# A change to a kernel

A Trainium2 kernel in Tile for eight cores. Each change is traced through the code before it is run; then its result is given, and at the end why.

## The inputs

From the reference program:

~~~python
kernel_name = 'mk_prb_d1_jaxref_r8_8b841f'
~~~

The reference program's inputs, by name, type and shape, before any split over the cores:

~~~text
L0_attn_x: bfloat16 [4, 1024, 128]
L0_attn_W_in: bfloat16 [128, 128]
L0_attn_Kx: bfloat16 [64, 1, 3]
L0_attn_Kz: bfloat16 [64, 1, 3]
L0_attn_W_xproj: bfloat16 [24, 64]
L0_attn_W_dt: bfloat16 [64, 8]
L0_attn_b_dt: bfloat16 [64]
L0_attn_A_log: bfloat16 [64, 8]
L0_attn_D: bfloat16 [64]
L0_attn_W_out: bfloat16 [128, 128]
L0_ffn_w12: bfloat16 [8, 512, 128]
L0_ffn_w3: bfloat16 [8, 128, 256]
L0_ffn_gate_w: bfloat16 [8, 128]
~~~

## The kernel

This version passes the check below.

~~~python
import ml_dtypes
import numpy as np
import concourse.bass as bass
from concourse import mybir
from concourse.libnrt import PhysicalAddress
from concourse.replica_groups import get_dma_mask_from_physical, logical_to_physical_core_id
A = mybir.ActivationFunctionType
OP = mybir.AluOpType
BF = mybir.dt.bfloat16
F32 = mybir.dt.float32
ALL = ("core_a", "core_b", "hbm")
LNEXP = "natural_log_exp_and_others"
SILU = "silu_and_others"
def input_shard_spec():
    return {
        "L0_attn_x": (("core_a", "core_b"), None, None),
        "L0_attn_W_dt": ("hbm", None),
        "L0_attn_b_dt": ("hbm",),
        "L0_attn_A_log": ("hbm", None),
        "L0_ffn_w12": (ALL, None, None),
        "L0_ffn_w3": (ALL, None, None),
    }
def _phys(arm, rank):
    return logical_to_physical_core_id(arm.logical - arm.logical % 8 + rank)
def _mask(arm, src, dst):
    return get_dma_mask_from_physical(_phys(arm, src), _phys(arm, dst))
def _consts():
    c = np.zeros((128, 128 + 64 + 256 + 256), np.float32)
    c[:, :128] = np.eye(128)
    for k in range(2):
        for p in range(128):
            c[p, 128 + 32 * k + 16 * k + p // 8] = -1.0
        for h in range(2):
            for ch in range(16):
                c[32 * h + 16 * k + ch, 192 + 128 * k + 8 * ch:192 + 128 * k + 8 * ch + 8] = 1.0
    c[:, 576:] = 1.0
    for h in range(2):
        for s in range(8):
            c[32 * h + s, 448 + s:576:8] = 1.0
    return c.astype(ml_dtypes.bfloat16)
ON_POOL = (3, 4, 5, 6, 7, 8, 9)
PRE = 4
POOL_GATES = (3, 4, 5, 6, 7)
def kernel(tc, ins, outs):
    nc = tc.nc
    E = mybir.EngineType
    x = ins["L0_attn_x"]
    out = outs[0]
    cscratch = nc.dram_tensor("cscratch", [64, 512], BF)
    cdram = nc.inline_tensor(_consts(), name="consts")
    with (
        tc.sbuf_pool(name="sb", bufs=1) as sb,
        tc.psum_pool(name="ps", bufs=1) as ps,
        tc.manual_schedule(engines={E.PE, E.Activation, E.DVE, E.Pool, E.SP}),
    ):
        def T(shape, dt, name):
            return sb.tile(shape, dt, name=name)
        def P(tag, shape, dt, name):
            return ps.tile(shape, dt, name=name, tag=tag, bufs={"m": 1, "h1": 2, "h2": 3, "po": 2}[tag])
        X = T([128, 4, 2, 128], BF, "X")
        Xo = T([128, 2, 2, 128], BF, "Xo")
        w12n = T([128, 2, 2, 128], BF, "w12n")
        w3n = T([128, 256], BF, "w3n")
        cst = T([128, 704], BF, "cst")
        win = T([128, 128], BF, "win")
        kk = T([128, 3], BF, "kk")
        wx0 = T([24, 64], BF, "wx0")
        al = T([128, 2], BF, "al")
        bdt = T([64, 1], BF, "bdt")
        wdtn = T([32, 8], BF, "wdtn")
        won = T([128, 128], BF, "won")
        dcb = T([128, 1], BF, "dcb")
        gwn = T([8, 128], BF, "gwn")
        ident = cst[:, :128]
        def xsrc(h):
            return x[0, 512 * h:512 * h + 512, :].rearrange("(b p j) d -> p b j d", p=128, j=2)
        nc.sync.dma_start(out=X[:, 0:2], in_=xsrc(0))
        nc.scalar.dma_start(out=X[:, 2:4], in_=xsrc(1))
        nc.sync.dma_start(out=w12n[:], in_=ins["L0_ffn_w12"][0].rearrange("(g p j) d -> p g j d", g=2, j=2))
        nc.scalar.dma_start(out=cst[:], in_=cdram[:])
        nc.sync.dma_start(out=w3n[:], in_=ins["L0_ffn_w3"][0])
        nc.scalar.dma_start(out=win[:], in_=ins["L0_attn_W_in"][:, :])
        nc.gpsimd.dma_start(out=kk[0:64, :], in_=ins["L0_attn_Kx"][:, 0, :])
        nc.gpsimd.dma_start(out=kk[64:128, :], in_=ins["L0_attn_Kz"][:, 0, :])
        nc.scalar.dma_start(out=wx0[:], in_=ins["L0_attn_W_xproj"][:, :])
        nc.gpsimd.dma_start(out=al[:], in_=ins["L0_attn_A_log"][:, :].flatten().rearrange("(k p) -> p k", k=2))
        nc.gpsimd.dma_start(out=gwn[:], in_=ins["L0_ffn_gate_w"][:, :])
        nc.gpsimd.dma_start(out=wdtn[:], in_=ins["L0_attn_W_dt"][:, :])
        pid = nc.partition_id(engines=[E.SP, E.DVE])
        half = pid % 2
        nc.sync.dma_start(
            out=Xo[:],
            in_=x[0, bass.ds(half * 512, 512), :].rearrange("(b p j) d -> p b j d", p=128, j=2),
        )
        nc.sync.dma_start(out=won[:], in_=ins["L0_attn_W_out"][:, :])
        nc.gpsimd.memset(dcb[:], 1.0)
        for h in range(2):
            nc.gpsimd.dma_start(out=bdt[32 * h:32 * h + 32, :], in_=ins["L0_attn_b_dt"][:].unsqueeze(1))
        nc.gpsimd.dma_start(out=dcb[0:64, :], in_=ins["L0_attn_D"][:].unsqueeze(1))
        nc.scalar.preload_act_table_set(LNEXP)
        eps = T([128, 1], F32, "eps")
        nc.vector.memset(eps[:], 1e-5)
        xnT = T([128, 1026], BF, "xnT")
        nc.vector.memset(xnT[:, 0:1], 0.0)
        nc.vector.memset(xnT[:, 1025:1026], 0.0)
        zeros = T([128, 512], BF, "zeros")
        nc.vector.memset(zeros[:], 0.0)
        def warm(dst, n):
            for _ in range(n):
                nc.tensor.matmul(dst, lhsT=zeros[:, :dst.shape[0]], rhs=zeros[:, :dst.shape[1]], start=True, stop=True,
                                 skip_group_check=True)
        wall = T([128, 8, 768], BF, "wall")
        ysend = T([32, 1024], BF, "ysend")
        yall = T([32, 2, 8, 512], BF, "yall")
        res = [T([128, 256], BF, f"res{b}") for b in range(2)]
        rall = [T([128, 8, 256], BF, f"rall{b}") for b in range(2)]
        with tc.collective(replica_groups=[list(range(8))],
                           shared_outs=[wall[:], yall[:], rall[0][:], rall[1][:]], sems=5) as cc:
            s_w, s_y0, s_y1, s_0, s_1 = cc.sems
            pwm = P("h2", [128, 512], F32, "pwm")
            warm(pwm[:], 5)
            pe1 = P("po", [128, 6, 128], BF, "pe1")
            for g in range(2):
                for j in range(2):
                    nc.tensor.transpose(pe1[:, 2 * g + j, :], w12n[:, g, j, :], ident)
            for j in range(2):
                nc.tensor.transpose(pe1[:, 4 + j, :], w3n[:, j::2], ident)
            warm(pwm[:], 2)
            st = T([128, 8, 6], F32, "st")
            rstd = T([128, 8], F32, "rstd")
            nb = T([128, 8], F32, "nb")
            m2 = T([128, 8], F32, "m2")
            d1 = T([128, 8], F32, "d1")
            q1 = T([128, 8], F32, "q1")
            lv = T([128, 8], F32, "lv")
            xn = T([128, 8, 128], BF, "xn")
            Xv = X[:].rearrange("p b j d -> p (b j) d")
            for i in range(8):
                nc.vector.bn_stats(st[:, i, :], Xv[:, i, :])
            nc.vector.tensor_tensor(d1[:], st[:, :, 1], st[:, :, 4], op=OP.subtract)
            nc.vector.tensor_tensor(q1[:], st[:, :, 2], st[:, :, 5], op=OP.add)
            nc.vector.tensor_tensor(d1[:], d1[:], d1[:], op=OP.mult)
            nc.vector.scalar_tensor_tensor(q1[:], d1[:], 32.0, q1[:], op0=OP.mult, op1=OP.add)
            nc.vector.tensor_tensor(m2[:], st[:, :, 1], st[:, :, 4], op=OP.add)
            a_abs = T([128, 2], F32, "a_abs")
            nc.scalar.activation(a_abs[:], al[:], A.Abs)
            a_e = T([128, 2], F32, "a_e")
            nc.scalar.activation(a_e[:], a_abs[:], A.Exp, scale=-1.0)
            a_l = T([128, 2], F32, "a_l")
            nc.scalar.activation(a_l[:], a_e[:], A.Ln, bias=1.0)
            nc.scalar.activation(lv[:], q1[:], A.Ln, scale=1.0 / 128, bias=eps[:])
            nc.scalar.activation(rstd[:], lv[:], A.Exp, scale=-0.5)
            wsend = T([128, 768], BF, "wsend")
            nc.scalar.activation(wsend[:], pe1[:].rearrange("p a b -> p (a b)"), A.Copy)
            inc = cc.remote_dma_broadcast_einops(wall[:], wsend[:], remote_sem=s_w, repeat="R p f -> S p R f")
            cc.wait_inc(s_w, inc, acquire=[wall[:]])
            nc.scalar.preload_act_table_set(SILU)
            wxr = T([24, 2, 2, 32], BF, "wxr")
            nc.vector.tensor_copy(wxr[:, :, 0, :], wx0[:, bass.ds(half * 32, 32)].unsqueeze(1).to_broadcast([24, 2, 32]))
            nc.vector.tensor_copy(wxr[:, :, 1, :], wx0[:, bass.ds(32 - half * 32, 32)].unsqueeze(1).to_broadcast([24, 2, 32]))
            pxw = P("m", [128, 24], BF, "pxw")
            nc.tensor.transpose(pxw[:], wxr[:].rearrange("r a b c -> r (a b c)"), cst[0:24, 0:24])
            pdt = P("h2", [8, 32], BF, "pdt")
            nc.tensor.transpose(pdt[:], wdtn[:], cst[0:32, 0:32])
            pgw = P("h2", [128, 8], BF, "pgw")
            nc.tensor.transpose(pgw[:], gwn[:], cst[0:8, 0:8])
            kf = T([128, 3], F32, "kf")
            nc.vector.tensor_copy(kf[:], kk[:])
            wk = T([128, 3, 128], BF, "wk")
            for k in range(3):
                nc.vector.tensor_scalar(wk[:, k, :], win[:], kf[:, k:k + 1], None, op0=OP.mult)
            nc.vector.scalar_tensor_tensor(nb[:], m2[:], -0.5, rstd[:], op0=OP.mult, op1=OP.mult)
            pw = P("po", [128, 3, 128], BF, "pw")
            for k in range(3):
                nc.tensor.transpose(pw[:, k, :], wk[:, k, :], ident)
            pr = P("h2", [128, 4, 128], BF, "pr")
            for i in range(4):
                nc.tensor.transpose(pr[:, i, :], Xo[:, i // 2, i % 2, :], ident)
            px = [P("h1", [128, 4, 128], BF, f"px{h}") for h in range(2)]
            wkR = T([128, 3, 64], BF, "wkR")
            wkT = T([128, 3, 128], BF, "wkT")
            def norm(eng, i):
                eng.tensor_scalar(xn[:, i, :], Xv[:, i, :], rstd[:, i:i + 1], nb[:, i:i + 1], op0=OP.mult, op1=OP.add)
            for i in (3, 7):
                norm(nc.gpsimd, i)
            for i in (0, 1, 2):
                norm(nc.vector, i)
            gwT = T([128, 8], BF, "gwT")
            nc.vector.tensor_copy(gwT[:], pgw[:])
            nc.vector.tensor_copy(wkR[:, :, 0:32], pw[:, :, bass.ds(half * 32, 32)])
            for i in (4, 5, 6):
                norm(nc.vector, i)
            nc.vector.tensor_copy(wkR[:, :, 32:64], pw[:, :, bass.ds(32 - half * 32, 32)])
            for i in range(8):
                nc.tensor.transpose(px[i // 4][:, i % 4, :], xn[:, i, :], ident)
            wdtT = T([8, 32], BF, "wdtT")
            nc.vector.tensor_copy(wdtT[:], pdt[:])
            wbc = T([128, 2, 16], BF, "wbc")
            nc.vector.tensor_copy(wbc[:], pxw[:, 8:24].unsqueeze(1).to_broadcast([128, 2, 16]))
            def xnT_out(h):
                return xnT[:, 1 + 512 * h:513 + 512 * h].rearrange("q (b p j) -> q b j p", b=2, j=2)
            nc.scalar.activation(xnT_out(0), px[0][:].rearrange("q (b j) p -> q b j p", b=2), A.Copy)
            xr = T([128, 4, 128], BF, "xr")
            nc.scalar.activation(xr[:], pr[:], A.Copy)
            nc.vector.tensor_copy(xnT_out(1), px[1][:].rearrange("q (b j) p -> q b j p", b=2))
            nc.scalar.activation(wkT[:], pw[:], A.Copy)
            bdf = T([64, 1], F32, "bdf")
            nc.gpsimd.tensor_copy(bdf[:], bdt[:])
            dcf = T([128, 1], F32, "dcf")
            nc.gpsimd.tensor_copy(dcf[:], dcb[:])
            pg = P("h2", [128, 5, 8], F32, "pg")
            nc.tensor.matmul(pg[:, 4, :], lhsT=cst[:, 576:704], rhs=gwT[:], start=True, stop=False, skip_group_check=True)
            pc = P("h1", [128, 512], F32, "pc")
            warm(pc[:], 3)
            for i in range(4):
                nc.tensor.matmul(pg[:, i, :], lhsT=xr[:, i, :], rhs=gwT[:], start=False, stop=(i == 3), skip_group_check=True)
            rsto = T([128, 4], F32, "rsto")
            nc.vector.tensor_copy(rsto[:], rstd[:, bass.ds(half * 4, 4)])
            mo = T([128, 4], F32, "mo")
            nc.vector.tensor_copy(mo[:], m2[:, bass.ds(half * 4, 4)])
            xnTo = T([128, 514], BF, "xnTo")
            nc.vector.tensor_copy(xnTo[:], xnT[:, bass.ds(half * 512, 514)])
            cor = T([128, 4, 8], F32, "cor")
            nc.vector.tensor_tensor(cor[:], pg[:, 4:5, :].to_broadcast([128, 4, 8]), mo[:].unsqueeze(2).to_broadcast([128, 4, 8]), op=OP.mult)
            sc = T([128, 4, 8], F32, "sc")
            nc.vector.scalar_tensor_tensor(sc[:], cor[:], -0.5, pg[:, 0:4, :], op0=OP.mult, op1=OP.add)
            top = T([128, 4, 8], F32, "top")
            for i in range(4):
                nc.vector.max(top[:, i, :], sc[:, i, :])
            mid = T([128, 4], F32, "mid")
            nc.vector.tensor_tensor(mid[:], top[:, :, 0], top[:, :, 1], op=OP.add)
            mk = T([128, 4, 8], F32, "mk")
            nc.vector.tensor_tensor(mk[:], sc[:], top[:, :, 1:2].to_broadcast([128, 4, 8]), op=OP.is_ge)
            th = T([128, 4, 8], F32, "th")
            nc.vector.scalar_tensor_tensor(th[:], mid[:].unsqueeze(2).to_broadcast([128, 4, 8]), -0.5, sc[:],
                                           op0=OP.mult, op1=OP.add)
            nc.vector.tensor_tensor(th[:], th[:], rsto[:].unsqueeze(2).to_broadcast([128, 4, 8]), op=OP.mult)
            for h in range(2):
                for k in range(3):
                    nc.tensor.matmul(pc[64 * h:64 * h + 64, :], lhsT=wkR[:, k, :], rhs=xnT[:, 512 * h + k:512 * h + k + 512],
                                     start=(k == 0), stop=(k == 2))
            xb = T([128, 512], BF, "xb")
            nc.scalar.activation(xb[:], pc[:], A.Silu)
            xe = T([128, 2, 1024], BF, "xe")
            for h in range(2):
                for k in range(2):
                    nc.sync.dma_start(
                        out=xe[:, k, 512 * h:512 * h + 512],
                        in_=xb[64 * h + 16 * k:64 * h + 16 * k + 16, :].unsqueeze(1).to_broadcast([16, 8, 512]))
            pmd = P("m", [128, 32], F32, "pmd")
            nc.tensor.matmul(pmd[:], lhsT=wxr[0:8].rearrange("r a b c -> r (a b c)"), rhs=wdtT[:], start=True, stop=True)
            wdt = T([128, 32], BF, "wdt")
            nc.vector.tensor_copy(wdt[:], pmd[:])
            nc.scalar.activation(th[:], th[:], A.Tanh)
            xF = T([128, 2, 2, 128], BF, "xF")
            nc.vector.tensor_copy(xF[:], xnTo[:, 1:513].rearrange("q (b p j) -> q b j p", b=2, j=2))
            gt = T([128, 4, 8], BF, "gt")
            nc.vector.scalar_tensor_tensor(gt[:], th[:], 1.0, mk[:], op0=OP.add, op1=OP.mult)
            pbc = P("po", [64, 512], F32, "pbc")
            warm(pbc[:], 2)
            for h in range(2):
                nc.tensor.matmul(pbc[32 * h:32 * h + 32, :], lhsT=wbc[64 * h:64 * h + 64].rearrange("q r n -> q (r n)"),
                                 rhs=xb[64 * h:64 * h + 64, :], start=True, stop=True)
            pgt = P("h1", [8, 4, 128], BF, "pgt")
            for i in range(4):
                nc.tensor.transpose(pgt[:, i, :], gt[:, i, :], ident)
            bct = T([64, 512], BF, "bct")
            nc.scalar.activation(bct[:], pbc[:], A.Tanh)
            nc.sync.dma_start(out=cscratch[:, :], in_=bct[:])
            gtT = T([8, 512], BF, "gtT")
            nc.vector.tensor_scalar(gtT[:], pgt[:].rearrange("e i p -> e (i p)"), 0.5, None, op0=OP.mult)
            gbc = T([128, 8, 512], BF, "gbc")
            for e in POOL_GATES:
                (nc.gpsimd if e < 6 else nc.sync).dma_start(out=gbc[:, e, :], in_=gtT[e:e + 1, :].unsqueeze(1).to_broadcast([1, 128, 512]))
            be = T([128, 1024], BF, "be")
            ce = T([128, 1024], BF, "ce")
            for n, dst in ((0, be), (8, ce)):
                for h in range(2):
                    nc.sync.dma_start(
                        out=dst[:, 512 * h:512 * h + 512],
                        in_=cscratch[32 * h + n:32 * h + n + 8, :].unsqueeze(0).to_broadcast([16, 8, 512]))
            xg = T([128, 8, 512], BF, "xg")
            xFf = xF[:].rearrange("q b j p -> q (b j p)")
            units = [(b, e) for b in range(2) for e in range(8)]
            hids, sl1s = {}, {}
            h1s, h2s = {}, {}
            def mm1(i, tag="h1"):
                b, e = units[i]
                h1s[i] = P(tag, [128, 2, 256], F32, "h1")
                for c in range(2):
                    nc.tensor.matmul(h1s[i][:, c, :], lhsT=wall[:, e, 128 * c:128 * c + 128],
                                     rhs=xF[:, b].rearrange("q j p -> q (j p)"), start=(c == 0), stop=(c == 1), skip_group_check=True)
            def mm2(i, fill=0):
                b, e = units[i]
                h2s[i] = P("h2", [128, 2, 256], F32, "h2")
                warm(h2s[i][:].rearrange("p c t -> p (c t)"), fill)
                for c in range(2):
                    nc.tensor.matmul(h2s[i][:, c, :], lhsT=wall[:, e, 256 + 128 * c:384 + 128 * c],
                                     rhs=xg[:, e, 256 * b:256 * b + 256], start=(c == 0), stop=(c == 1), skip_group_check=True)
            def silu(i):
                sl1s[i] = sb.tile([128, 2, 256], BF, name="sl1", tag="sl1", bufs=10)
                nc.scalar.activation(sl1s[i][:], h1s[i][:], A.Silu)
            def mult(i):
                hid = sb.tile([128, 2, 256], BF, name="hid", tag="hid", bufs=10)
                hids[i] = hid
                if i in ON_POOL:
                    h2c = sb.tile([128, 2, 256], BF, name="h2c", tag="h2c", bufs=6)
                    nc.scalar.activation(h2c[:], h2s[i][:], A.Copy)
                    nc.gpsimd.tensor_tensor(hid[:], h2c[:], sl1s[i][:], op=OP.mult)
                else:
                    nc.vector.tensor_tensor(hid[:], h2s[i][:], sl1s[i][:], op=OP.mult)
            def down(i):
                b, e = units[i]
                for j in range(2):
                    for c in range(2):
                        nc.tensor.matmul(po[b][:, j, :], lhsT=hids[i][:, c, 128 * j:128 * j + 128],
                                         rhs=wall[:, e, 512 + 128 * c:640 + 128 * c], start=False, stop=False, skip_group_check=True)
            def gate_psum(e):
                pgb = P("h2", [128, 512], F32, "pgb")
                nc.tensor.matmul(pgb[:], lhsT=cst[0:8, e:e + 1].to_broadcast([8, 128]), rhs=gtT[:], start=True, stop=True)
                nc.vector.tensor_tensor(xg[:, e, :], xFf, pgb[:], op=OP.mult)
            for i in range(2):
                mm1(i)
            mm1(2, "po")
            mm1(3, "m")
            for i in range(3):
                gate_psum(i)
            pd = P("po", [64, 512], F32, "pd")
            for h in range(2):
                nc.tensor.matmul(pd[32 * h:32 * h + 32, :], lhsT=wdt[64 * h:64 * h + 64, :], rhs=xb[64 * h:64 * h + 64, :],
                                 start=True, stop=True)
            for i in range(PRE):
                silu(i)
            for i in range(3):
                mm2(i)
            pwo = P("h1", [128, 128], BF, "pwo")
            nc.tensor.transpose(pwo[:], won[:], ident)
            pwy = P("m", [32, 2, 128], BF, "pwy")
            for h in range(2):
                nc.tensor.transpose(pwy[:, h, :], won[:, 32 * h:32 * h + 32], ident)
            nc.scalar.preload_act_table_set(LNEXP)
            na = T([128, 2], F32, "na")
            nc.vector.scalar_tensor_tensor(na[:], al[:], 0.0, a_l[:], op0=OP.max, op1=OP.add)
            nc.vector.tensor_scalar(na[:], na[:], 1e-4, -1.0, op0=OP.add, op1=OP.mult)
            q = T([128, 2, 1024], BF, "q")
            dec = T([128, 2, 1024], F32, "dec")
            u = T([128, 2, 1024], BF, "u")
            drv = T([128, 2, 1024], F32, "drv")
            ss = T([128, 2, 1024], BF, "ss")
            steps = [(0, 0), (1, 0), (0, 1), (1, 1)]
            et = T([64, 512], F32, "et")
            nc.scalar.activation(et[:], pd[:], A.Exp, bias=bdf[:])
            woD = T([128, 128], BF, "woD")
            nc.scalar.activation(woD[:], pwo[:], A.Copy, scale=dcf[:])
            woY = T([32, 2, 128], BF, "woY")
            nc.scalar.activation(woY[:], pwy[:], A.Copy)
            mult(0)
            mult(1)
            nc.vector.tensor_scalar(et[:], et[:], float(np.expm1(1e-4)), float(np.expm1(1.0)), op0=OP.max, op1=OP.min)
            delta = T([64, 512], BF, "delta")
            nc.scalar.activation(delta[:], et[:], A.Ln, bias=1.0)
            mult(2)
            for h in range(2):
                s = slice(512 * h, 512 * h + 512)
                nc.vector.tensor_tensor(u[:, :, s], xe[:, :, s], be[:, s].unsqueeze(1).to_broadcast([128, 2, 512]), op=OP.mult)
            for k, h in steps:
                s = slice(512 * h, 512 * h + 512)
                pq = P("h1", [128, 512], F32, "pq")
                nc.tensor.matmul(pq[:], lhsT=cst[32 * h:32 * h + 32, 192 + 128 * k:320 + 128 * k],
                                 rhs=delta[32 * h:32 * h + 32, :], start=True, stop=True)
                nc.scalar.activation(dec[:, k, s], pq[:], A.Exp, scale=na[:, k:k + 1])
            po = [P("po", [128, 2, 128], F32, f"po{b}") for b in range(2)]
            for b in range(2):
                nc.tensor.matmul(po[b][:].rearrange("p a d -> p (a d)"), lhsT=ident, rhs=Xo[:, b].rearrange("p j d -> p (j d)"),
                                 start=True, stop=False, skip_group_check=True)
            pz = P("m", [128, 512], F32, "pz")
            for k in range(3):
                nc.tensor.matmul(pz[:], lhsT=wkT[:, k, :], rhs=xnTo[:, k:k + 512], start=(k == 0), stop=(k == 2))
            nc.scalar.preload_act_table_set(SILU)
            def gate(e, eng):
                eng.tensor_tensor(xg[:, e, :], xFf, gbc[:, e, :], op=OP.mult)
            for e in POOL_GATES:
                gate(e, nc.gpsimd)
            def clamp(k, s):
                nc.vector.tensor_scalar(dec[:, k, s], dec[:, k, s], 1e-4, None, op0=OP.max)
            def drive(k, s):
                nc.vector.scalar_tensor_tensor(drv[:, k, s], dec[:, k, s], 1.0, u[:, k, s], op0=OP.subtract, op1=OP.mult)
            def scan(k, h):
                s = slice(512 * h, 512 * h + 512)
                init = 0.0 if h == 0 else ss[:, k, 511:512]
                nc.vector.tensor_tensor_scan(ss[:, k, s], dec[:, k, s], drv[:, k, s], init, op0=OP.mult, op1=OP.add)
            def outm(s):
                nc.vector.tensor_tensor(q[:, :, s], ss[:, :, s], ce[:, s].unsqueeze(1).to_broadcast([128, 2, 512]), op=OP.mult)
            lo, hi = slice(0, 512), slice(512, 1024)
            clamp(0, lo)
            drive(0, lo)
            clamp(1, lo)
            scan(0, 0)
            drive(1, lo)
            clamp(slice(0, 2), hi)
            scan(1, 0)
            drive(slice(0, 2), hi)
            outm(lo)
            scan(0, 1)
            scan(1, 1)
            outm(hi)
            pys = {}
            def y_sum(h):
                pys[h] = P("m", [32, 512], F32, "py")
                for k in range(2):
                    nc.tensor.matmul(pys[h][:], lhsT=cst[:, 128 + 32 * k:160 + 32 * k], rhs=q[:, k, 512 * h:512 * h + 512],
                                     start=(k == 0), stop=(k == 1))
            def y_send(h):
                nc.scalar.activation(ysend[:, 512 * h:512 * h + 512], pys[h][:], A.Copy)
                sem = (s_y0, s_y1)[h]
                inc = cc.remote_dma_broadcast_einops(yall[:, h], ysend[:, 512 * h:512 * h + 512], remote_sem=sem,
                                                     repeat="R c t -> S c R t")
                cc.wait_inc(sem, inc, acquire=[yall[:, h]])
            def start_po(b):
                for j in range(2):
                    nc.tensor.matmul(po[b][:, j, :], lhsT=xz[:, 256 * b + j:256 * b + 256:2], rhs=woD[:], start=False, stop=False,
                                     skip_group_check=True)
            yo = T([32, 2, 512], BF, "yo")
            def get_y():
                yf = yall[:].rearrange("c h r t -> c (h r t)")
                for h in range(2):
                    nc.vector.tensor_copy(yo[:, h, :], yf[:, bass.ds(half * 4096 + (pid // 2) * 1024 + h * 512, 512)])
            def y_mm(b):
                for j in range(2):
                    for h in range(2):
                        nc.tensor.matmul(po[b][:, j, :], lhsT=yo[:, h, 256 * b + j:256 * b + 256:2], rhs=woY[:, h, :],
                                         start=False, stop=False, skip_group_check=True)
            def finish(b):
                nc.scalar.activation(res[b][:], po[b][:].rearrange("p a d -> p (a d)"), A.Copy)
                sem = (s_0, s_1)[b]
                ov = out[:, :, :].rearrange("g (h b p j) d -> b p (g h) (j d)", h=2, b=2, j=2)
                for arm in tc.SwitchCoreId([E.Pool, E.SP], n=128):
                    r = arm.logical % 8
                    dst = PhysicalAddress.from_phys(_phys(arm, 0), node_id=arm.node_id_4)
                    cc.remote_dma(rall[b][:, r, :], res[b][:], remote_sem=sem, pid=dst.pnc, routing_id=dst.rid,
                                  dma_engine_mask=_mask(arm, r, 0))
                    if r == 0:
                        cc.wait_inc(sem, sum(_mask(arm, k, 0).bit_count() for k in range(8)), acquire=[rall[b][:]])
                        nc.sync.dma_start(out=ov[b], in_=rall[b][:])
            xz = T([128, 512], BF, "xz")
            nc.scalar.activation(xz[:], pz[:], A.Silu)
            def run(plan):
                calls = dict(s=silu, m=mult, a=mm1, b=mm2, d=down, Y=y_sum, S=y_send, F=finish)
                for op in plan.split():
                    if op == "P":
                        start_po(0)
                        start_po(1)
                    elif op == "G":
                        get_y()
                    elif op == "Z":
                        y_mm(0)
                        y_mm(1)
                    else:
                        calls[op[0]](int(op[1:]))
            mm1(4)
            mm1(5)
            for i in range(3, 6):
                mm2(i)
            for i in range(3):
                down(i)
            mult(3)
            run("s4 m4 a6 b6 s5 m5 a7 b7 P s6 m6 a8 b8 d3 s7 Y0 m7 a9 b9 d4 s8 S0 m8 a10 b10 d5 s9 m9 a11 b11 d6 s10 m10 "
                "a12 b12 d7 s11 m11 a13 b13 d8 s12 Y1 m12 a14 b14 d9 S1 s13 m13 a15 b15 d10 s14 G m14 d11 s15 m15 d12 Z F0 d13 d14 d15 F1")
~~~

## The check

Each version is built for the chip and then run in the instruction-level simulator with its race detector on. The run must end, and the outputs must be finite and agree with the reference within bounds. A version can fail by a data race, a semaphore race, a deadlock, NaN or inf, wrong values, a read of memory that it has not written, or a refusal by the build. The simulator fills memory that was never written with NaN and refuses most reads of bytes that still belong to an earlier tile. Tile gives a tile its slot at its first write; tiles of one tag take their slots in the order in which the code first writes them, while other ready work may be reordered; a deadlock over slots is found when the kernel is built.

## Change 1, to the kernel above

~~~diff
--- before.py
+++ after.py
@@ -267,6 +267,9 @@
             bct = T([64, 512], BF, "bct")
             nc.scalar.activation(bct[:], pbc[:], A.Tanh)
             nc.sync.dma_start(out=cscratch[:, :], in_=bct[:])
+            na = T([128, 2], F32, "na")
+            nc.vector.scalar_tensor_tensor(na[:], al[:], 0.0, a_l[:], op0=OP.max, op1=OP.add)
+            nc.vector.tensor_scalar(na[:], na[:], 1e-4, -1.0, op0=OP.add, op1=OP.mult)
             gtT = T([8, 512], BF, "gtT")
             nc.vector.tensor_scalar(gtT[:], pgt[:].rearrange("e i p -> e (i p)"), 0.5, None, op0=OP.mult)
             gbc = T([128, 8, 512], BF, "gbc")
@@ -321,10 +324,11 @@
                 nc.vector.tensor_tensor(xg[:, e, :], xFf, pgb[:], op=OP.mult)
             for i in range(2):
                 mm1(i)
+            gate_psum(0)
             mm1(2, "po")
+            gate_psum(1)
             mm1(3, "m")
-            for i in range(3):
-                gate_psum(i)
+            gate_psum(2)
             pd = P("po", [64, 512], F32, "pd")
             for h in range(2):
                 nc.tensor.matmul(pd[32 * h:32 * h + 32, :], lhsT=wdt[64 * h:64 * h + 64, :], rhs=xb[64 * h:64 * h + 64, :],
@@ -339,9 +343,6 @@
             for h in range(2):
                 nc.tensor.transpose(pwy[:, h, :], won[:, 32 * h:32 * h + 32], ident)
             nc.scalar.preload_act_table_set(LNEXP)
-            na = T([128, 2], F32, "na")
-            nc.vector.scalar_tensor_tensor(na[:], al[:], 0.0, a_l[:], op0=OP.max, op1=OP.add)
-            nc.vector.tensor_scalar(na[:], na[:], 1e-4, -1.0, op0=OP.add, op1=OP.mult)
             q = T([128, 2, 1024], BF, "q")
             dec = T([128, 2, 1024], F32, "dec")
             u = T([128, 2, 1024], BF, "u")
@@ -350,37 +351,36 @@
             steps = [(0, 0), (1, 0), (0, 1), (1, 1)]
             et = T([64, 512], F32, "et")
             nc.scalar.activation(et[:], pd[:], A.Exp, bias=bdf[:])
+            mult(0)
+            nc.vector.tensor_scalar(et[:], et[:], float(np.expm1(1e-4)), float(np.expm1(1.0)), op0=OP.max, op1=OP.min)
+            delta = T([64, 512], BF, "delta")
+            nc.scalar.activation(delta[:], et[:], A.Ln, bias=1.0)
+            mult(1)
+            mult(2)
+            for h in range(2):
+                s = slice(512 * h, 512 * h + 512)
+                nc.vector.tensor_tensor(u[:, :, s], xe[:, :, s], be[:, s].unsqueeze(1).to_broadcast([128, 2, 512]), op=OP.mult)
             woD = T([128, 128], BF, "woD")
             nc.scalar.activation(woD[:], pwo[:], A.Copy, scale=dcf[:])
             woY = T([32, 2, 128], BF, "woY")
             nc.scalar.activation(woY[:], pwy[:], A.Copy)
-            mult(0)
-            mult(1)
-            nc.vector.tensor_scalar(et[:], et[:], float(np.expm1(1e-4)), float(np.expm1(1.0)), op0=OP.max, op1=OP.min)
-            delta = T([64, 512], BF, "delta")
-            nc.scalar.activation(delta[:], et[:], A.Ln, bias=1.0)
-            mult(2)
-            for h in range(2):
-                s = slice(512 * h, 512 * h + 512)
-                nc.vector.tensor_tensor(u[:, :, s], xe[:, :, s], be[:, s].unsqueeze(1).to_broadcast([128, 2, 512]), op=OP.mult)
+            po = [P("po", [128, 2, 128], F32, f"po{b}") for b in range(2)]
+            for b in range(2):
+                nc.tensor.matmul(po[b][:].rearrange("p a d -> p (a d)"), lhsT=ident, rhs=Xo[:, b].rearrange("p j d -> p (j d)"),
+                                 start=True, stop=False, skip_group_check=True)
+            mm2(3)
             for k, h in steps:
                 s = slice(512 * h, 512 * h + 512)
                 pq = P("h1", [128, 512], F32, "pq")
                 nc.tensor.matmul(pq[:], lhsT=cst[32 * h:32 * h + 32, 192 + 128 * k:320 + 128 * k],
                                  rhs=delta[32 * h:32 * h + 32, :], start=True, stop=True)
                 nc.scalar.activation(dec[:, k, s], pq[:], A.Exp, scale=na[:, k:k + 1])
-            po = [P("po", [128, 2, 128], F32, f"po{b}") for b in range(2)]
-            for b in range(2):
-                nc.tensor.matmul(po[b][:].rearrange("p a d -> p (a d)"), lhsT=ident, rhs=Xo[:, b].rearrange("p j d -> p (j d)"),
-                                 start=True, stop=False, skip_group_check=True)
-            pz = P("m", [128, 512], F32, "pz")
-            for k in range(3):
-                nc.tensor.matmul(pz[:], lhsT=wkT[:, k, :], rhs=xnTo[:, k:k + 512], start=(k == 0), stop=(k == 2))
-            nc.scalar.preload_act_table_set(SILU)
             def gate(e, eng):
                 eng.tensor_tensor(xg[:, e, :], xFf, gbc[:, e, :], op=OP.mult)
             for e in POOL_GATES:
                 gate(e, nc.gpsimd)
+            mult(3)
+            nc.scalar.preload_act_table_set(SILU)
             def clamp(k, s):
                 nc.vector.tensor_scalar(dec[:, k, s], dec[:, k, s], 1e-4, None, op0=OP.max)
             def drive(k, s):
@@ -443,11 +443,15 @@
                         cc.wait_inc(sem, sum(_mask(arm, k, 0).bit_count() for k in range(8)), acquire=[rall[b][:]])
                         nc.sync.dma_start(out=ov[b], in_=rall[b][:])
             xz = T([128, 512], BF, "xz")
-            nc.scalar.activation(xz[:], pz[:], A.Silu)
             def run(plan):
                 calls = dict(s=silu, m=mult, a=mm1, b=mm2, d=down, Y=y_sum, S=y_send, F=finish)
                 for op in plan.split():
-                    if op == "P":
+                    if op == "X":
+                        pz = P("h1", [128, 512], F32, "pz")
+                        for k in range(3):
+                            nc.tensor.matmul(pz[:], lhsT=wkT[:, k, :], rhs=xnTo[:, k:k + 512], start=(k == 0), stop=(k == 2))
+                        nc.scalar.activation(xz[:], pz[:], A.Silu)
+                    elif op == "P":
                         start_po(0)
                         start_po(1)
                     elif op == "G":
@@ -459,10 +463,9 @@
                         calls[op[0]](int(op[1:]))
             mm1(4)
             mm1(5)
-            for i in range(3, 6):
-                mm2(i)
+            mm2(4)
+            mm2(5)
             for i in range(3):
                 down(i)
-            mult(3)
-            run("s4 m4 a6 b6 s5 m5 a7 b7 P s6 m6 a8 b8 d3 s7 Y0 m7 a9 b9 d4 s8 S0 m8 a10 b10 d5 s9 m9 a11 b11 d6 s10 m10 "
-                "a12 b12 d7 s11 m11 a13 b13 d8 s12 Y1 m12 a14 b14 d9 S1 s13 m13 a15 b15 d10 s14 G m14 d11 s15 m15 d12 Z F0 d13 d14 d15 F1")
+            run("s4 m4 a6 b6 s5 m5 a7 b7 d3 s6 m6 a8 b8 d4 s7 m7 a9 b9 Y0 d5 s8 m8 a10 b10 S0 d6 s9 m9 a11 b11 d7 s10 a12 b12 "
+                "s11 a13 d8 Y1 s12 a14 S1 d9 s13 X a15 P m10 b13 s14 m11 b14 s15 d10 m12 b15 d11 m13 d12 G m14 d13 Z F0 m15 d14 d15 F1")
~~~

### Trace

1. Hunks in diff order.
 - `na` and its two DVE operations move up, before `gtT`. They touch `al` and `a_l`.
 - `gate_psum(0..2)` are interleaved with `mm1(2,"po")` and `mm1(3,"m")`. Tags h2, po, m.
 - The old `na` lines go.
 - `mult(0)`, the `et` clamp, `delta`, `mult(1)`, `mult(2)` and `u` now precede `woD`/`woY`. The two `po` seeds move before the `pq` loop, and `mm2(3)` is issued between them and that loop. `pz` leaves tag m. `mult(3)` and the SILU preload follow the `gate` loop.
 - `xz` is computed inside `run` under op "X", with `pz` under tag h1.
 - The calls after `mm1(5)` become `mm2(4)`, `mm2(5)`, and the plan string is reordered.

2. Move of `na`. Does `a_l` exist by then? `nc.scalar.activation(a_l[:], a_e[:], A.Ln, bias=1.0)` stands far earlier, and `al` is loaded by a DMA at the top. The first reader of `na` is `scale=na[:, k:k + 1]` in the `pq` loop, later than both places. Two small SBUF operations on DVE are legal, and the tile's bytes are unchanged. Closed by the earlier `a_l` line.

3. Tag h2 (3 slots) runs pwm, pdt, pgw, pr, pg, pgb0, pgb1, pgb2, h2(0), h2(1), h2(2), h2(3). Can an interleaved `gate_psum` block PE? pgb0, pgb1 and pgb2 need the h2 slots of pdt (`wdtT` copy on DVE), pr (`xr` copy on ACT) and pg (`cor` and `sc` on DVE) released. All of those precede it in code and wait on nothing later. `mm1(2,"po")` takes the slot of pw, whose readers are the `wkR` and `wkT` copies; `mm1(3,"m")` takes that of pmd, read by `wdt`. No cycle.

4. Tag po runs pe1, pw, pbc, h1(2), pd, po0, po1. po0 needs `silu(2)`, and po1 needs the `et` Exp that reads pd. Both are on ACT before the seeds, and the Exp waits only for pd and `bdf`. The seeds use `start=True` over [128, 256], in separate banks, before any `down`. A Trainium skill page, PSUM, says the first matmul of a group clears the written bits and later ones accumulate; that order is kept.

5. `mult(0)` ahead of the `et` clamp. It reads `h2s[0]` and `sl1s[0]`; unit 0 is not in `ON_POOL`, so DVE does it. Its inputs come from `mm2(0)` on PE and `silu(0)` on ACT, neither of which needs `et`. `mm2(3)` takes the third-back h2 slot, that of h2(0), released by `mult(0)`. Slots are in order there.

6. Operands of the moved `mm2(3)`. `units = [(b, e) for b in range(2) for e in range(8)]`, so `units[3]` is (0, 3). The matmuls read `lhsT=wall[:, 3, 256+128c:384+128c]` and `rhs=xg[:, e, 256 * b:256 * b + 256]`, which is `xg[:, 3, 0:256]`. The question is who writes that slice first.
 Writers of `xg`: `gate_psum(e)` writes `xg[:, e, :]` and is called for 0, 1 and 2 only. The other writer is `eng.tensor_tensor(xg[:, e, :], xFf, gbc[:, e, :], op=OP.mult)` in `gate`, called by `for e in POOL_GATES: gate(e, nc.gpsimd)` with `POOL_GATES = (3, 4, 5, 6, 7)`. So e = 3 is written only by `gate(3, nc.gpsimd)`.

7. Position of that gate. In the new text the sequence is `po` seeds, `mm2(3)`, the four `pq` trips, then `def gate` and the loop over `POOL_GATES`. The read of `xg[:, 3, 0:256]` is therefore traced before its only write. Dependencies come from program order over earlier accesses, so `mm2(3)` gets no wait for a write of `xg[:, 3, 0:256]`. `gate(3)`, coming later, becomes a write after a read and is held until `mm2(3)` ends. Could Pool overtake by luck? No, because that same ordering holds it back. The old text had `for i in range(3, 6): mm2(i)` after the gates.

8. Could other bytes stand in at e = 3? `xg = T([128, 8, 512], BF, "xg")` is a tile of its own in a bufs=1 pool, with no memset. `warm` inside `mm2` has `fill=0` and writes PSUM only. The `gbc` DMA for e = 3 fills `gbc`, not `xg`. So 256 columns in each of 128 partitions are read before any write, on every schedule and every core.

9. What follows. The simulator holds NaN in never-written memory. h2(3) would carry it through `mult(3)` (ACT copy to `h2c`, Pool product) into `down(3)` and `po[0]`, hence into `res[0]`. The read itself comes before any of that.

10. The next `mm2` calls: `mm2(4)` and `mm2(5)` stand after the gates and read e = 4, 5, written by then. They need h2(1) and h2(2) freed by `mult(1)` and `mult(2)`. Closed.

11. Plan string. `pz` under h1: "s13 X a15". Tag h1 near the end is h1(12), h1(13), h1(14), pz, h1(15). pz needs `s13`, issued before it. h1(15) needs pz or h1(14) released: the `xz` Silu is on ACT right after pz, and `s14` reads h1(14), finished on PE earlier. `b13` comes after `m10`, `b14` after `m11`, `b15` after `m12`; each frees the h2 slot three back. "P" reads `xz` after X, and F0 follows d0..d7, P and Z. py0 follows pwy in tag m, freed by `woY`. No cycle appears.

12. Weighing. Slots, accumulation and the shifted `pz` all close. The one fault is certain: `mm2(3)` reads `xg[:, 3, 0:256]` before `gate(3)` writes it. It should be met as a read of never-written memory; the NaN in the output is its consequence and the next most likely label.

Verdict before the run: it reads memory that it has not written, or goes out of bounds (chance of passing: 3 in 100).

### Result

The version read memory that it had not written, or went out of bounds.

~~~text
concourse.bass_interp.WorkerFailure: Worker process crashed during simulation: 1 (exit code 1), 2 (exit code 1), 3 (exit code 1), 4 (exit code 1), 5 (exit code 1), 6 (exit code 1), 7 (exit code 1), 8 (exit code 1)
Worker 1 raised RuntimeError: Attempt to read data for sbuf tensor xg_351 (id: 73) accessed memory that's uninitialized
(The other workers' errors are in this exception's `raised`, and on stderr.)
~~~

## Trying a fix

Steps 6 to 8 found it. Their `xg` is the message's `xg_351`, id 73; worker 1 shows its read, and eight workers crashed. `mm2(3)` must follow `gate(3, nc.gpsimd)`. Moving that one call keeps the `pq` matmuls from queueing on PE behind a Pool result.

~~~diff
--- before.py
+++ after.py
@@ -369,5 +369,4 @@
                 nc.tensor.matmul(po[b][:].rearrange("p a d -> p (a d)"), lhsT=ident, rhs=Xo[:, b].rearrange("p j d -> p (j d)"),
                                  start=True, stop=False, skip_group_check=True)
-            mm2(3)
             for k, h in steps:
                 s = slice(512 * h, 512 * h + 512)
@@ -380,4 +379,5 @@
             for e in POOL_GATES:
                 gate(e, nc.gpsimd)
+            mm2(3)
             mult(3)
             nc.scalar.preload_act_table_set(SILU)
~~~

`gate(3)` now precedes `mm2(3)`, so the read gets a wait on its writer, and `mult(3)` still follows. Order in tag h2 stays h2(2), h2(3), h2(4), and `gate` on Pool needs only `xF` and `gbc`, so no cycle arises. The risk is a second fault hidden so far: `pz` under h1, where h1(15) waits for the `xz` Silu, or `m15` after the switch of F0. Both trace clean. Chance of passing: 90 in 100.

The patched version passed the check.

The run confirms that `mm2(3)` reads written bytes once it stands after the `gate` loop, and that neither the late `pz` nor `m15` after F0 hid a second fault; the patched version was not run on a chip. The patch cures the fault. It gives up one part of the change: `mm2(3)` no longer goes to PE ahead of the four `pq` matmuls. `mm2(4)` and `mm2(5)` already stood after their gates and need no mending.

## Why change 1 failed

Tile takes dependencies from program order, so a read that stands before the only write of its bytes gets no wait on that write; the later write waits for the read instead. Here `mm2(3)` stood before `gate(3, nc.gpsimd)`, the only writer of `xg[:, 3, 0:256]`. The message names the tensor, and the slice follows from the code. In the passing kernel, `for i in range(3, 6): mm2(i)` stood after the gates, which protected these lines.

A chip would be harmed too (not run): by the code, unit 3's product would use whatever bytes SBUF held and carry them through `mult(3)` and `down(3)` into `po[0]`.

The trace in hindsight. The trace's verdict before the run was right, by the real cause. Steps 6 and 7 decided it, and they hold: the writers of `xg` were listed and `gate(3, nc.gpsimd)` was placed after the read.

The tag order of step 3 holds: tag h2 has 3 slots and the order before pgb0 is pdt, pgw, pr, pg.

The result settles the choice of label in step 12: the read is met before any NaN in an output. The slot order of step 11 is supported by the patched version, which keeps the same plan and passed.

To carry over. When a call is moved earlier past code that fills its operand, list every writer of the exact slice it reads and check that the writes that precede it in program order cover that slice.
